# A change to a kernel

A Trainium2 kernel in Tile for eight cores. Each change is traced through the code before it is run; then its result is given, and at the end why.

## The inputs

From the reference program:

~~~python
kernel_name = 'mk_adaln_ffn_d1_seqx_r4_d3d012'
_drawn_inputs = setup_float32
def setup_float32(seed: int=0):
    np.random.seed(seed)
    _w = jnp.asarray
    def _rec_inputs():
        import jax
        import jax.numpy as jnp
        _rk = jax.random.key(0)
        x = -1.394e-06 + 0.9999 * jax.random.normal(jax.random.fold_in(_rk, 1), (4, 512, 512), jnp.float32)
        _lenS = 512 - jax.random.randint(jax.random.fold_in(_rk, 7), (4,), 0, max(1, 512 // 4) + 1, jnp.int32)
        _lenS2 = 512 - jax.random.randint(jax.random.fold_in(_rk, 8), (4,), 0, max(1, 512 // 4) + 1, jnp.int32)
        cond_2048 = -0.00499425 + 1.0058 * jax.random.normal(jax.random.fold_in(_rk, 11), (4, 512), jnp.float32)
        return (x, cond_2048)
    x, cond_2048 = _rec_inputs()
    def _L0_cond_setup():
        import jax, jax.numpy as jnp
        import numpy as np
        B, T, D = (16, 128, 512)
        key = jax.random.key(0)
        k0, k1, k2, k3 = jax.random.split(key, 4)
        scale = 1.0 / np.sqrt(D)
        return {'initial_state': jax.random.normal(k0, (B, D), jnp.float32), 'inputs': jax.random.normal(k1, (B, T, D), jnp.float32), 'W_ih': jax.random.normal(k2, (D, 3 * D), jnp.float32) * scale, 'W_hh': jax.random.normal(k3, (D, 3 * D), jnp.float32) * scale, 'b_ih': jnp.zeros((3 * D,), jnp.float32), 'b_hh': jnp.zeros((3 * D,), jnp.float32)}
    _L0_cond_all = _L0_cond_setup()
    _L0_cond_in = {k: v for k, v in _L0_cond_all.items() if k in ('W_ih', 'W_hh', 'b_ih', 'b_hh')}
    del _L0_cond_all
    def _L0_ffn_setup():
        import jax, jax.numpy as jnp
        import numpy as np
        B, T, D, E, H = (4, 512, 512, 4, 2048)
        TOPK = 2
        CAPACITY_FACTOR = 1
        key = jax.random.key(0)
        k0, k1, k2, k3 = jax.random.split(key, 4)
        x = jax.random.normal(k0, (B, T, D), dtype=jnp.float32)
        Wg = jax.random.normal(k1, (D, E), dtype=jnp.float32) * 0.02
        bg = jnp.zeros((E,), dtype=jnp.float32)
        W1 = jax.random.normal(k2, (E, D, H), dtype=jnp.float32) * (1.0 / np.sqrt(D))
        W2 = jax.random.normal(k3, (E, H, D), dtype=jnp.float32) * (1.0 / np.sqrt(H))
        return {'x': x, 'Wg': Wg, 'bg': bg, 'W1': W1, 'W2': W2}
    _L0_ffn_all = _L0_ffn_setup()
    _L0_ffn_in = {k: v for k, v in _L0_ffn_all.items() if k in ('Wg', 'bg', 'W1', 'W2')}
    del _L0_ffn_all
    return {'x': x, 'cond_2048': cond_2048, 'L0_cond_W_ih': _L0_cond_in['W_ih'], 'L0_cond_W_hh': _L0_cond_in['W_hh'], 'L0_cond_b_ih': _L0_cond_in['b_ih'], 'L0_cond_b_hh': _L0_cond_in['b_hh'], 'L0_ffn_Wg': _L0_ffn_in['Wg'], 'L0_ffn_bg': _L0_ffn_in['bg'], 'L0_ffn_W1': _L0_ffn_in['W1'], 'L0_ffn_W2': _L0_ffn_in['W2']}
def setup_float32(seed=0):
    import zlib
    import numpy as np
    out = dict(_drawn_inputs(seed))
    spreads = {'L0_cond_b_ih': (0.0, 0.1), 'L0_cond_b_hh': (0.0, 0.1), 'L0_ffn_bg': (0.0, 0.1)}
    factors = {'cond_2048': 3.948}
    for name, (base, spread) in spreads.items():
        noise = np.random.default_rng([zlib.crc32(name.encode()), seed]).standard_normal(out[name].shape)
        drawn = base * np.exp(spread * noise) if base else spread * noise
        out[name] = jnp.asarray(drawn.astype(out[name].dtype))
    for name, factor in factors.items():
        out[name] = (out[name] * factor).astype(out[name].dtype)
    return out
def setup_inputs():
    return {k: jnp.asarray(v).astype(jnp.bfloat16) for k, v in setup_float32(0).items()}
~~~

## The kernel

This version passes the check below.

~~~python
from contextlib import ExitStack
from concourse import mybir, bass
import concourse.tile as tile
from concourse.replica_groups import get_cc_xor_peer_info
BF = mybir.dt.bfloat16
F32 = mybir.dt.float32
AF = mybir.ActivationFunctionType
OP = mybir.AluOpType
AX = mybir.AxisListType
ALL = [list(range(8))]
L = 8
C = 64 // L
W = 16
M = 3
LEAD = W + M
NT = 88
NQ = NT // L
NCOL = 4 * C
E = 4
PIECES = ((0, 256), (256, 256))
NQP = len(PIECES)
CAP = 112
TOL = 512 * 4 * 8 * 2.0 ** -18
NEG = -1.0e30
PE_ORDER = "gn1 gr0 gz0 gr1 gt0 gn0 s0A s1A r0A r1A s1B s0B n0A r0B n1A n0B r1B z0B z0A n1B gz1 z1B i0 z1A gt1 i1"
SPLIT = "0A 0B 1A"
PE_FIRST = "gr1 gt0 gt1 gn1 r1A r1B n1A n1B gz0 z0A gr0 r0A r0B gn0 n0A n0B z0B gz1 z1A z1B i0 i1"
ACT_ORDER = "R0 R1 Z0 T0 Z1 T1"
DVE_ORDER = "m0 m1 y0 q0 y1 h0 q1 h1"
POOL_ORDER = "b0 b1 c0 f1 c1 f0"
NEEDS = {"R0": "r0A r0B s0A s0B", "R1": "r1A r1B s1A s1B", "Z0": "z0A z0B", "Z1": "z1A z1B", "T0": "i0", "T1": "i1",
         "b0": "Z0", "b1": "Z1", "m0": "R0 n0A n0B", "m1": "R1 n1A n1B", "i0": "m0 gt0", "i1": "m1 gt1", "y0": "Z0", "y1": "Z1",
         "q0": "T0 Z0", "q1": "T1 Z1", "h0": "q0 y0", "h1": "q1 y1", "f0": "q0 y0", "f1": "q1 y1", "c0": "h0", "c1": "h1",
         "d0": "R0", "d1": "R1",
         **{"s" + u + h: "gr" + u for u in "01" for h in "AB"},
         **{p + u + h: "g" + p + u for p in "rnz" for u in "01" for h in "AB"}}
def order(emit, *lists):
    lists = [(i, l.split()) for i, l in enumerate(lists)]
    done = set()
    todo = {o for _, l in lists for o in l}
    while any(l for _, l in lists):
        for i, l in lists:
            if l and all(n in done or n not in todo for n in NEEDS.get(l[0], "").split()):
                o = l.pop(0)
                done.add(o)
                emit(o, i)
                break
        else:
            raise ValueError("the lists cannot be merged")
def input_shard_spec():
    return {}
def kernel(tc, ins, outs):
    nc = tc.nc
    out = outs[0]
    x, cond = ins["x"], ins["cond_2048"]
    w1d, w2d = ins["L0_ffn_W1"], ins["L0_ffn_W2"]
    pid = nc.sync.partition_id()
    with ExitStack() as es:
        cst = es.enter_context(tc.sbuf_pool(name="cst", bufs=1))
        gsb = ExitStack()
        gp = gsb.enter_context(tc.sbuf_pool(name="gp", bufs=1))
        asb = ExitStack()
        ap_ = asb.enter_context(tc.sbuf_pool(name="ap", bufs=1))
        wih = [ap_.tile([128, 4, 512], BF, name=f"wih{g}") for g in range(3)]
        whh = [gp.tile([128, 4, 512], BF, name=f"whh{g}") for g in range(3)]
        xtok = ap_.tile([NT, 4, 512], BF, name="xtok")
        ET = mybir.EngineType
        ms = ExitStack()
        ms.enter_context(tc.manual_schedule(engines={ET.Activation, ET.DVE, ET.PE, ET.Pool, ET.SP}))
        xres = cst.tile([128, 2, 512], BF, name="xres")
        xr = x.rearrange("b t d -> t b d")
        for arm in tc.SwitchCoreId([ET.SP]):
            t0 = arm.logical % 8 * 64 - LEAD
            lo, hi = max(-t0, 0), min(512 - t0, NT)
            for a_, b_ in ((lo, hi), (0, lo), (hi, NT)) if hi - lo < NT else ((0, 64), (64, NT)):
                if a_ < b_:
                    t = (t0 + a_) % 512
                    nc.sync.dma_start(out=xtok[a_:b_], in_=xr[t:t + b_ - a_])
        rows = ap_.tile([40, 128], BF, name="rows")
        nc.scalar.dma_start(out=rows[0:12], in_=ins["L0_cond_b_ih"].rearrange("(j p) -> j p", p=128))
        nc.scalar.dma_start(out=rows[12:24], in_=ins["L0_cond_b_hh"].rearrange("(j p) -> j p", p=128))
        nc.scalar.dma_start(out=rows[24:40], in_=cond.rearrange("b (k p) -> (b k) p", p=128))
        wg8 = cst.tile([128, 4, 8], BF, name="wg8")
        wg = wg8[:, :, 0:E]
        bg8 = cst.tile([1, 8], BF, name="bg8")
        nc.gpsimd.memset(wg8[:], 0.0)
        nc.gpsimd.memset(bg8[:], NEG)
        bg = cst.tile([128, E], BF, name="bg")
        for g in (1, 2, 0):
            nc.sync.dma_start(out=wih[g][:], in_=ins["L0_cond_W_ih"].rearrange("(k p) n -> p k n", p=128)[:, :, g * 512:(g + 1) * 512])
        for g in (0, 2, 1):
            nc.sync.dma_start(out=whh[g][:], in_=ins["L0_cond_W_hh"].rearrange("(k p) n -> p k n", p=128)[:, :, g * 512:(g + 1) * 512])
        nc.sync.dma_start(out=bg8[:, 0:E], in_=ins["L0_ffn_bg"][:].unsqueeze(0))
        nc.sync.dma_start(out=wg, in_=ins["L0_ffn_Wg"].rearrange("(k p) e -> p k e", p=128))
        nc.sync.dma_start(out=bg[:], in_=ins["L0_ffn_bg"][:].unsqueeze(0).broadcast_to([128, E]))
        w1 = [cst.tile([128, 4, 2048], BF, name=f"w1_{e}") for e in range(E)]
        w2 = [cst.tile([128, 16, 512], BF, name=f"w2_{e}") for e in range(E)]
        for b in range(4):
            nc.sync.dma_start(out=xres[b % 2 * 64:b % 2 * 64 + 64, b // 2, :], in_=x[b, bass.ds(pid * 64, 64), :])
        for e in range(E):
            nc.sync.dma_start(out=w1[e][:], in_=w1d[e].rearrange("(k p) h -> p k h", p=128))
            nc.sync.dma_start(out=w2[e][:], in_=w2d[e].rearrange("(c p) d -> p c d", p=128))
        ones = cst.tile([128, 128], F32, name="ones")
        oneb = cst.tile([128, 128], BF, name="oneb")
        ident = cst.tile([128, 128], BF, name="ident")
        nc.vector.memset(oneb[:], 1.0)
        nc.vector.memset(ones[:], 1.0)
        nc.gpsimd.affine_select(out=ident[:], in_=ones[:], pattern=[[-1, 128]], compare_op=OP.is_equal, fill=0.0, base=0, channel_multiplier=1)
        pm = cst.tile([128, 8], F32, name="pm")
        nc.vector.memset(pm[:], 0.0)
        nc.vector.memset(pm[:, 0:1], 1.0)
        pid_v = nc.vector.partition_id()
        is0 = cst.tile([128, 1], F32, name="is0")
        big = cst.tile([128, 1], F32, name="big")
        nc.vector.tensor_copy(is0[:], pm[:, bass.ds(pid_v, 1)])
        nc.vector.tensor_scalar(out=big[:], in0=is0[:], scalar1=1.0e30, scalar2=None, op0=OP.mult)
        froz = cst.tile([128, NT], F32, name="froz")
        nc.vector.memset(froz[:], 0.0)
        nc.vector.tensor_copy(froz[:, 0:LEAD], big[:].broadcast_to([128, LEAD]))
        iot = cst.tile([128, CAP], BF, name="iot")
        nc.gpsimd.iota(iot[:], pattern=[[1, CAP]], base=0, channel_multiplier=0, allow_small_or_imprecise_dtypes=True)
        rme = cst.tile([24, 8], F32, name="rme")
        nc.gpsimd.iota(rme[:], pattern=[[-1, 8]], base=0, channel_multiplier=1, allow_small_or_imprecise_dtypes=True)
        s24 = cst.tile([24, 8], F32, name="s24")
        s24b = cst.tile([24, 8], F32, name="s24b")
        sel24 = cst.tile([24, 8, 128], BF, name="sel24")
        nc.gpsimd.tensor_scalar(out=s24[:], in0=rme[:], scalar1=0.0, scalar2=None, op0=OP.is_equal)
        for v in (8.0, 16.0):
            nc.gpsimd.tensor_scalar(out=s24b[:], in0=rme[:], scalar1=v, scalar2=None, op0=OP.is_equal)
            nc.gpsimd.tensor_add(s24[:], s24[:], s24b[:])
        nc.gpsimd.tensor_copy(sel24[:], s24[:].unsqueeze(2).broadcast_to([24, 8, 128]))
        identf = cst.tile([128, 128], F32, name="identf")
        nc.gpsimd.affine_select(out=identf[:], in_=ones[:], pattern=[[-1, 128]], compare_op=OP.is_equal, fill=0.0, base=0, channel_multiplier=1)
        kp = cst.tile([128, 6, 2, E], BF, name="kp")
        H = cst.tile([128, 4, 4, C, L], BF, name="H")
        hW = cst.tile([128, 4, NCOL], F32, name="hW")
        hL = cst.tile([128, 4, NCOL], F32, name="hL")
        hb = [gp.tile([128, 2, NCOL], BF, name=f"hb0{u}") for u in range(2)]
        hf = [gp.tile([128, 2, NCOL], F32, name=f"hf0{u}") for u in range(2)]
        bib = cst.tile([128, 24], BF, name="bib")
        bi, bh = bib[:, 0:12], bib[:, 12:24]
        h0 = cst.tile([128, 4, 4], BF, name="h0")
        bsum = cst.tile([128, 12], F32, name="bsum")
        bhn = gp.tile([128, 4, NCOL], BF, name="bhn")
        xT = ap_.tile([128, 4, 4, NT], BF, name="xT")
        gi = [[gp.tile([128, L, 2, 4, NQ], BF, name=f"gi{g}{u}") for u in range(2)] for g in range(3)]
        for u in range(2):
            nc.vector.memset(hf[u][:], 0.0)
        nc.scalar.preload_act_table(AF.Sigmoid)
        psA = gsb.enter_context(tc.psum_pool(name="psA", bufs=1))
        GI_BANKS = ("z0", "z1", "n0")
        with tc.psum_pool(name="pp", bufs=4) as pp, tc.psum_pool(name="pr_", bufs=1) as prw:
            gbank = [psA.tile([128, 512], F32, name="p" + n) for n in GI_BANKS]
            wm = gbank[0][:, 0:128]
            def busy(n):
                for _ in range(n):
                    nc.tensor.matmul(wm, oneb[:], oneb[:], start=True, stop=True)
            busy(31)
            prt = prw.tile([128, 40], BF, name="prt")
            nc.tensor.transpose(prt[:], rows[:], ident[0:40, 0:40])
            for b in range(4):
                pt = pp.tile([128, 4, NT], BF, name="pt")
                for k in range(4):
                    nc.tensor.transpose(pt[:, k, :], xtok[:, b, k * 128:(k + 1) * 128], ident[0:NT, 0:NT])
                if b % 2 == 0:
                    nc.scalar.activation(xT[:, :, b, :], pt[:], AF.Copy)
                else:
                    nc.vector.tensor_copy(xT[:, :, b, :], pt[:])
            nc.vector.tensor_copy(bib[:], prt[:, 0:24])
            nc.vector.tensor_copy(h0[:], prt[:, 24:40].rearrange("p (b k) -> p k b", b=4))
            nc.vector.tensor_copy(bsum[:], bi)
            nc.vector.tensor_add(bsum[:, 0:8], bsum[:, 0:8], bh[:, 0:8])
            nc.vector.tensor_copy(bhn[:], bh[:, 8:12].unsqueeze(2).broadcast_to([128, 4, NCOL]))
            n0 = W // L + 1
            for u in range(2):
                nc.vector.tensor_scalar(out=hf[u][:].rearrange("p k (b i) -> p k b i", b=4)[:, :, :, 0:n0],
                                        in0=h0[:, 2 * u:2 * u + 2].unsqueeze(3).broadcast_to([128, 2, 4, n0]), scalar1=is0[:], scalar2=None, op0=OP.mult)
        gs = [gp.tile([128, 8, C, M], F32, name=f"gs{u}") for u in range(2)]
        gt = [gp.tile([128, 8, C, M], F32, name=f"gt{u}") for u in range(2)]
        g0 = [gp.tile([128, 8, C], F32, name=f"g0{u}") for u in range(2)]
        gz = gp.tile([128, 8, C, M], F32, name="gz")
        lead = lambda g, u: gi[g][u][:, 0:M].rearrange("p r j b q -> p (j b) q r")[:, :, 0:C]
        kbi = lambda v: v.rearrange("p k (b i) -> p (k b) i", b=4)
        for i, j in enumerate((4, 5, 6, 7, 8, 9, 10, 11, 2, 3, 0, 1)):
            g, jj = j // 4, j % 4
            used = NT if i < 3 else M + W + 64
            u = jj // 2
            pg = gbank[i % 3][:, 0:4 * NT].rearrange("p (b q r) -> p b q r", b=4, q=NQ)
            for k in range(4):
                nc.tensor.matmul(pg.rearrange("p b q r -> p b (q r)")[:, :, 0:used], wih[g][:, k, jj * 128:(jj + 1) * 128], xT[:, k, :, 0:used], start=(k == 0), stop=(k == 3))
            dst = gi[g][u][:, :, jj % 2].rearrange("p r b q -> p b q r")
            if g == 1:
                nc.vector.scalar_tensor_tensor(out=dst, in0=pg, scalar=bsum[:, j:j + 1], in1=froz[:].rearrange("p (q r) -> p q r", r=L).unsqueeze(1).broadcast_to([128, 4, NQ, L]), op0=OP.add, op1=OP.add)
            elif j in (9, 11):
                nc.vector.tensor_scalar(out=dst, in0=pg, scalar1=bsum[:, j:j + 1], scalar2=None, op0=OP.add)
            else:
                nc.scalar.activation(dst, pg, AF.Identity, bias=bsum[:, j:j + 1])
            if g == 1 and j % 2:
                nc.scalar.activation(gs[u][:], lead(1, u), AF.Sigmoid)
                nc.gpsimd.tensor_mul(g0[u][:], gs[u][:, :, :, 0], kbi(hf[u][:]))
            if g == 2 and j % 2:
                eng = (nc.gpsimd, nc.vector)[u]
                nc.scalar.activation(gt[u][:], lead(2, u), AF.Tanh)
                if u:
                    eng.scalar_tensor_tensor(out=gt[u][:], in0=gs[u][:], scalar=1.0, in1=gt[u][:], op0=OP.subtract, op1=OP.mult)
                else:
                    eng.tensor_scalar(out=gz[:], in0=gs[u][:], scalar1=-1.0, scalar2=None, op0=OP.add)
                    eng.tensor_mul(gt[u][:], gz[:], gt[u][:])
                h = kbi(hf[u][:])
                for m in range(M):
                    if m:
                        eng.tensor_mul(g0[u][:], h, gs[u][:, :, :, m])
                    if m == M - 1:
                        eng.tensor_sub(kbi(hb[u][:]), g0[u][:], gt[u][:, :, :, m])
                    eng.tensor_sub(h, g0[u][:], gt[u][:, :, :, m])
        ms.close()
        asb.close()
        st = gsb.enter_context(tc.sbuf_pool(name="st", bufs=2))
        ps = gsb.enter_context(tc.psum_pool(name="ps", bufs=1))
        S = W + L
        v4 = lambda t: t.rearrange("p j (b i) -> p j b i", b=4)
        hs = [t[:] for t in hb]
        fs = [t[:] for t in hf]
        ms = ExitStack()
        ms.enter_context(tc.manual_schedule(engines={mybir.EngineType.Activation, mybir.EngineType.DVE, mybir.EngineType.PE, mybir.EngineType.Pool}))
        T = lambda n, dt: [st.tile([128, 2, NCOL], dt, name=f"{n}{u}")[:] for u in range(2)]
        for s in range(S):
            r_, q0 = (M + s) % L, (M + s) // L
            full = {n: (psA if n in GI_BANKS else ps).tile([128, 512], F32, name=f"p{n}") for n in [g + u for g in "rnzt" for u in "01"]}
            acc = {g: [full[g + u][:, 0:2 * NCOL].rearrange("p (k c) -> p k c", k=2) for u in "01"] for g in "rnzt"}
            rg, t1, nn, z, zh, q, hs2 = T("rg", F32), T("t1", BF), T("nn", F32), T("z", F32), T("zh", F32), T("q", BF), T("hb", BF)
            zb = T("zb", BF)
            if s == W - 1:
                fs2 = [hW[:, 2 * u:2 * u + 2] for u in range(2)]
            elif s == S - 1:
                fs2 = [hL[:, 2 * u:2 * u + 2] for u in range(2)]
            else:
                fs2 = T("hf", F32)
            hv = [H[:, 2 * u:2 * u + 2, :, :, s - W] for u in range(2)] if s >= W else None
            GI = {"r": 0, "z": 1, "t": 2}
            def emit(o, i):
                if o[0] == "d":
                    nc.tensor.matmul(full["r" + o[1]][:, 256:384], oneb[:], oneb[:], start=True, stop=True, skip_group_check=True)
                elif o[0] == "g":
                    g, u = o[1], int(o[2])
                    if g == "n":
                        nc.tensor.matmul(acc["n"][u], ident[:], bhn[:, 2 * u:2 * u + 2], start=True, stop=False, skip_group_check=True)
                    else:
                        nc.tensor.matmul(v4(acc[g][u]), ident[:], gi[GI[g]][u][:, r_, :, :, q0:q0 + C], start=True, stop=False, skip_group_check=True)
                elif o[0] in "rnzs":
                    u, kh = int(o[1]), "AB".index(o[2])
                    split = o[1:] in SPLIT.split() and s > 0 and o[0] in "rs"
                    if o[0] == "s" and not split:
                        return
                    src = (zbs if o[0] == "s" else qs if split else hs)[kh]
                    for j in (2 * u, 2 * u + 1):
                        for k in (2 * kh, 2 * kh + 1):
                            nc.tensor.matmul(acc["r" if o[0] == "s" else o[0]][u][:, j % 2, :], whh["rzn".index("r" if o[0] == "s" else o[0])][:, k, j * 128:(j + 1) * 128], src[:, k % 2, :],
                                             start=False, stop=(k == 3 and o[0] != "s"), skip_group_check=True)
                else:
                    u = int(o[1])
                    if o[0] == "i":
                        nc.tensor.matmul(acc["t"][u], ident[:], t1[u], start=False, stop=True, skip_group_check=True)
                    elif o[0] == "R":
                        nc.scalar.activation(rg[u], acc["r"][u], AF.Sigmoid)
                    elif o[0] == "Z":
                        nc.scalar.activation(z[u], acc["z"][u], AF.Sigmoid)
                    elif o[0] == "T":
                        nc.scalar.activation(nn[u], acc["t"][u], AF.Tanh, scale=-1.0)
                    elif o[0] == "m":
                        nc.vector.tensor_mul(t1[u], rg[u], acc["n"][u])
                    elif o[0] == "y":
                        (nc.vector, nc.gpsimd)[i - 2].tensor_mul(zh[u], z[u], fs[u])
                    elif o[0] == "f":
                        nc.gpsimd.tensor_add(fs2[u], zh[u], q[u])
                    elif o[0] == "b" and "AB"[u] in SPLIT and s < S - 1:
                        (nc.vector, nc.gpsimd)[i - 2].tensor_mul(zb[u], z[u], fs[u])
                    elif o[0] == "c" and W <= s < S - 1:
                        if i == 1:
                            nc.scalar.activation(hv[u], v4(hs2[u]), AF.Copy)
                        else:
                            nc.gpsimd.tensor_copy(hv[u], v4(hs2[u]))
                    elif o[0] == "q":
                        nc.vector.scalar_tensor_tensor(out=q[u], in0=z[u], scalar=1.0, in1=nn[u], op0=OP.subtract, op1=OP.mult)
                    elif o[0] == "h":
                        nc.vector.tensor_add(v4(hs2[u]) if s < S - 1 else hv[u], v4(zh[u]), v4(q[u]))
            order(emit, PE_ORDER if s else PE_FIRST, ACT_ORDER, DVE_ORDER, POOL_ORDER)
            hs, fs, zbs, qs = hs2, fs2, zb, q
        for _ in range(5):
            nc.tensor.matmul(full["r0"][:, 256:384], oneb[:], oneb[:], start=True, stop=True, skip_group_check=True)
        ms.close()
        gsb.close()
        fps = ExitStack()
        fp = fps.enter_context(tc.sbuf_pool(name="fp", bufs=1))
        ms = ExitStack()
        ms.enter_context(tc.manual_schedule(engines={ET.Activation, ET.DVE, ET.PE, ET.Pool, ET.SP}))
        bad = cst.tile([1, 1], mybir.dt.int32, name="bad")
        hL4 = hL[:].rearrange("p k (b i) -> p k b i", b=4)
        hW4 = hW[:].rearrange("p k (b i) -> p k b i", b=4)
        Hv = H[:].rearrange("p k b i s -> p k (b i s)")
        F = lambda n, sh, dt=F32: fp.tile(sh, dt, name=n)
        htok = [F(f"htok{g}", [128, 512], BF) for g in range(2)]
        key, dd, na, asg, prob, rs = (F(n, [128, 2, E]) for n in ("key", "dd", "na", "asg", "prob", "rs"))
        lrk = [[F(f"lrk{e}{g}", [128, 1]) for g in range(2)] for e in range(E)]
        pr2 = F("pr2", [128, 2, E])
        kT = F("kT", [24, 128], BF)
        mx = F("mx", [128, 2, 8])
        sm = F("sm", [128, 2])
        kS = F("kS", [1, E, 2, 128])
        S = [F(f"S{e}", [128, 2, CAP], BF) for e in range(E)]
        SpT = [F(f"SpT{e}", [CAP, 2, 128], BF) for e in range(E)]
        tokT = [[F(f"tokT{e}{u}", [128, 2, CAP], BF) for u in range(2)] for e in range(E)]
        h1 = [F(f"h1_{e}", [128, 16, CAP], BF) for e in range(E)]
        ks, wt, occ = (F(n, [CAP, E]) for n in ("ks", "wt", "occ"))
        nks = F("nks", [CAP, 1])
        cnt, w = ([F(f"{n}{e}", [CAP, 1]) for e in range(E)] for n in ("cnt", "w"))
        jl = F("jl", [128, 2, 128], BF)
        ev = F("ev", [128, 41])
        dj = F("dj", [128, 4, 4, C - 1])
        kbs = ExitStack()
        kbp = kbs.enter_context(tc.sbuf_pool(name="kbp", bufs=1))
        kB = [kbp.tile([CAP, 16, 128], F32, name=f"kB{e}") for e in range(E)]
        kD = nc.dram_tensor("kD", [8, 2 * E * 128], F32)
        pd = ExitStack()
        pda = pd.enter_context(tc.psum_pool(name="pda", bufs=1))
        pdb_ = ExitStack()
        pdb = pdb_.enter_context(tc.psum_pool(name="pdb", bufs=1))
        pl = pdb.tile([128, 2, 8], F32, name="pl")
        lg = pl[:, :, 0:E]
        ptg = [pda.tile([128, 2, CAP], F32, name=f"ptg{u}") for u in range(2)]
        def busy(n):
            for _ in range(n):
                nc.tensor.matmul(ptg[0][:].rearrange("p k c -> p (k c)")[:, 0:128], oneb[:], oneb[:], start=True, stop=True)
        for g in range(2):
            nc.tensor.matmul(pl[:, g, :], oneb[0:1, :], bg8[:], start=True, stop=False)
            for k in range(4):
                nc.tensor.matmul(pl[:, g, :], Hv[:, k, g * 128:(g + 1) * 128], wg8[:, k, :], start=False, stop=(k == 3))
        for g in range(2):
            nc.vector.max(out=mx[:, g, :], in_=pl[:, g, :])
        nc.vector.tensor_add(sm[:], mx[:, :, 0], mx[:, :, 1])
        nc.vector.tensor_tensor(out=na[:], in0=lg, in1=mx[:, :, 1:2].broadcast_to([128, 2, E]), op=OP.is_lt)
        nc.vector.scalar_tensor_tensor(out=dd[:], in0=lg, scalar=2.0, in1=sm[:].unsqueeze(2).broadcast_to([128, 2, E]), op0=OP.mult, op1=OP.subtract)
        nc.vector.scalar_tensor_tensor(out=key[:], in0=na[:], scalar=NEG, in1=dd[:], op0=OP.mult, op1=OP.add)
        pk = pdb.tile([24, 128], BF, name="pk")
        ph = pdb.tile([128, 2, 4, 128], BF, name="ph")
        for g in range(2):
            for k in range(4):
                nc.tensor.transpose(ph[:, g, k, :], Hv[:, k, g * 128:(g + 1) * 128], ident[:])
        for g in range(2):
            nc.scalar.activation(htok[g][:], ph[:, g].rearrange("p k d -> p (k d)"), AF.Copy)
        nc.scalar.activation(prob[:], dd[:], AF.Sigmoid)
        nc.scalar.preload_act_table(AF.Gelu)
        nc.gpsimd.tensor_scalar(out=asg[:], in0=na[:], scalar1=-1.0, scalar2=1.0, op0=OP.mult, op1=OP.add)
        nc.gpsimd.tensor_copy(kp[:, 0], key[:])
        nc.gpsimd.tensor_sub(rs[:], key[:], kp[:, 0])
        nc.gpsimd.tensor_copy(kp[:, 1], rs[:])
        nc.gpsimd.tensor_sub(kp[:, 2], rs[:], kp[:, 1])
        nc.gpsimd.tensor_copy(kp[:, 3], asg[:])
        nc.gpsimd.tensor_mul(prob[:], prob[:], asg[:])
        nc.gpsimd.tensor_copy(kp[:, 4], prob[:])
        nc.gpsimd.tensor_sub(pr2[:], prob[:], kp[:, 4])
        nc.gpsimd.tensor_copy(kp[:, 5], pr2[:])
        busy(10)
        pbl = [pda.tile([128, 2, 2, 128], F32, name=f"pbl{i}") for i in range(2)]
        at = lambda e: pbl[0][:, e // 3] if e in (0, 3) else pbl[1][:, e - 1]
        def keys(e):
            if e == 0:
                for g in range(2):
                    nc.tensor.matmul(at(0)[:, g, :], key[:, g, 0:1].broadcast_to([128, 128]), identf[:], start=True, stop=True)
            else:
                for g in range(2):
                    nc.tensor.matmul(at(e)[:, g, :], sel24[:, g * E + e, :], kT[:], start=True, stop=True)
        def rank(e):
            for g in range(2):
                nc.vector.tensor_scalar(out=jl[:], in0=at(e), scalar1=key[:, g, e:e + 1], scalar2=None, op0=OP.is_gt, op1=OP.add, accum_out=lrk[e][g][:])
            for g in range(2):
                nc.vector.tensor_scalar(out=S[e][:, g, :], in0=iot[:], scalar1=lrk[e][g][:], scalar2=None, op0=OP.is_equal)
        def gather(e):
            for k in range(4):
                for g in range(2):
                    nc.tensor.matmul(ptg[k // 2][:, k % 2, :], htok[g][:, k * 128:(k + 1) * 128], S[e][:, g, :], start=(g == 0), stop=(g == 1))
            for u in range(2):
                if e == 0 and u == 0:
                    nc.scalar.activation(tokT[e][u][:], ptg[u][:], AF.Copy)
                else:
                    nc.vector.tensor_copy(tokT[e][u][:], ptg[u][:])
        def up(e, q):
            p = p1.tile([128, 4, CAP], F32, name="ph1")
            for c in range(4):
                for k in range(4):
                    c_ = 4 * q + c
                    nc.tensor.matmul(p[:, c, :], w1[e][:, k, c_ * 128:(c_ + 1) * 128], tokT[e][k // 2][:, k % 2, :], start=(k == 0), stop=(k == 3))
            nc.scalar.activation(h1[e][:, 4 * q:4 * q + 4, :], p[:], AF.Gelu)
        def slots():
            pks = pq.tile([CAP, E, 6], F32, name="pks")
            psT = pq.tile([CAP, E, 2, 128], BF, name="psT")
            for e in range(E):
                for g in range(2):
                    nc.tensor.matmul(pks[:, e], S[e][:, g, :], kp[:, :, g, e], start=(g == 0), stop=(g == 1))
            for e in range(E):
                for g in range(2):
                    nc.tensor.transpose(psT[:, e, g, :], S[e][:, g, :], ident[:])
            nc.vector.tensor_reduce(out=ks[:], in_=pks[:, :, 0:3], axis=AX.X, op=OP.add)
            nc.vector.tensor_reduce(out=wt[:], in_=pks[:, :, 4:6], axis=AX.X, op=OP.add)
            nc.vector.tensor_copy(occ[:], pks[:, :, 3])
            nc.vector.tensor_scalar(out=nks[:], in0=ks[:, 3:4], scalar1=-1.0, scalar2=None, op0=OP.mult)
            for e in range(E):
                nc.vector.tensor_copy(SpT[e][:], psT[:, e])
        def cut(e):
            if e < 3:
                nc.vector.tensor_scalar(out=kB[e][:], in0=kB[e][:], scalar1=ks[:, e:e + 1], scalar2=None, op0=OP.is_gt, op1=OP.add, accum_out=cnt[e][:])
            else:
                nc.scalar.activation(kB[e][:], kB[e][:], AF.Sign, bias=nks[:], accum_out=cnt[e][:])
            nc.gpsimd.tensor_scalar(out=cnt[e][:], in0=cnt[e][:], scalar1=511.5 if e < 3 else -1024.0, scalar2=None, op0=OP.is_lt)
            nc.gpsimd.tensor_mul(w[e][:], wt[:, e:e + 1], cnt[e][:])
            nc.gpsimd.tensor_mul(cnt[e][:], cnt[e][:], occ[:, e:e + 1])
            nc.gpsimd.tensor_mul(ev[0:CAP, 32 + e:33 + e], cnt[e][:], occ[:, e:e + 1])
        nc.gpsimd.memset(ev[:], 0.0)
        keys(0)
        busy(14)
        nc.tensor.transpose(pk[:], kp[:, 0:3].rearrange("p s g e -> p (s g e)"), ident[:])
        rank(0)
        nc.vector.tensor_copy(kT[:], pk[:])
        gather(0)
        for e in range(1, E):
            keys(e)
        pdb_.close()
        p1 = pd.enter_context(tc.psum_pool(name="p1", bufs=2))
        pq = pd.enter_context(tc.psum_pool(name="pq", bufs=1))
        rank(1)
        nc.scalar.activation(kS[:, 0:4:3], pbl[0][0:1], AF.Copy)
        nc.scalar.activation(kS[:, 1:3], pbl[1][0:1], AF.Copy)
        with tc.collective(replica_groups=ALL, shared_outs=[kD[:]], sems=1) as cc:
            (rv,) = cc.sems
            inc = cc.remote_dma_broadcast_einops(kD[:], kS[:].rearrange("o e g p -> o (e g p)"), remote_sem=rv, repeat="R o f -> S (R o) f")
            cc.wait_inc(rv, inc, acquire=[kD[:]])
        nc.gpsimd.tensor_copy(ev[:, 0:16].rearrange("p (k b) -> p k b", k=4), hL4[:, :, :, C - 1])
        nc.gpsimd.tensor_copy(ev[:, 16:32].rearrange("p (k b) -> p k b", k=4), hW4[:, :, :, 0])
        nc.gpsimd.tensor_sub(dj[:], hL4[:, :, :, 0:C - 1], hW4[:, :, :, 1:C])
        nc.gpsimd.tensor_add(ev[:, 36:40], asg[:, 0, :], asg[:, 1, :])
        kDv = kD[:].rearrange("r (e g p) -> e r (g p)", g=2, e=E)
        for e in range(E):
            nc.sync.dma_start(out=kB[e][:].rearrange("p (r g) k -> p r (g k)", g=2), in_=kDv[e].unsqueeze(0).broadcast_to([CAP, 8, 256]))
        up(0, 0)
        up(0, 1)
        gather(1)
        rank(2)
        up(0, 2)
        up(0, 3)
        rank(3)
        gather(2)
        up(1, 0)
        up(1, 1)
        gather(3)
        up(1, 2)
        slots()
        cut(0)
        up(1, 3)
        nc.vector.scalar_tensor_tensor(out=dj[:], in0=dj[:], scalar=1.0, in1=dj[:], op0=OP.mult, op1=OP.mult, accum_out=ev[:, 40:41])
        cut(1)
        cut(2)
        for e in (2, 3):
            for q in range(4):
                up(e, q)
        cut(3)
        kbs.close()
        late = fps.enter_context(tc.sbuf_pool(name="late", bufs=1))
        evA = late.tile([128, 8, 41], F32, name="evA")
        y = [late.tile([CAP, E, PIECES[q][1]], BF, name=f"y{q}") for q in range(NQP)]
        outl = [[late.tile([128, PIECES[q][1]], BF, name=f"outl{q}{g}") for g in range(2)] for q in range(NQP)]
        pd.close()
        p2 = fps.enter_context(tc.psum_pool(name="p2", bufs=3))
        po = fps.enter_context(tc.psum_pool(name="po", bufs=4))
        LQ, HW = NQP - 1, PIECES[-1][1] // 2
        ylast = [late.tile([CAP, HW], BF, name=f"ylast{h}") for h in range(2)]
        def down(q, after=None):
            for e in range(E):
                c0, n = PIECES[q]
                for h in range(2 if q == LQ and e == E - 1 else 1):
                    n_ = HW if q == LQ and e == E - 1 else n
                    dst = ylast[h][:] if n_ < n else y[q][:, e, :]
                    py = p2.tile([CAP, 512], F32, name="py")[:, 0:n_]
                    for c in range(16):
                        nc.tensor.matmul(py, h1[e][:, c, :], w2[e][:, c, c0 + h * n_:c0 + (h + 1) * n_], start=(c == 0), stop=(c == 15))
                    nc.vector.tensor_scalar(out=dst, in0=py, scalar1=w[e][:], scalar2=None, op0=OP.mult)
                if e == 0 and after:
                    after()
        def back(q):
            for g in range(2):
                pout = po.tile([128, 512], F32, name="pout")[:, 0:PIECES[q][1]]
                for e in range(E):
                    nc.tensor.matmul(pout, SpT[e][:, g, :], y[q][:, e, :], start=(e == 0), stop=(e == E - 1))
                nc.vector.tensor_add(outl[q][g][:], pout, xres[:, g, PIECES[q][0]:sum(PIECES[q])])
        def back_last():
            q, c0 = LQ, PIECES[-1][0]
            for g in range(2):
                pout = [po.tile([128, 512], F32, name="pout")[:, 0:HW] for h in range(2)]
                for h in range(2):
                    for e in range(E - 1):
                        nc.tensor.matmul(pout[h], SpT[e][:, g, :], y[q][:, e, h * HW:(h + 1) * HW], start=(e == 0), stop=False)
                for h in range(2):
                    nc.tensor.matmul(pout[h], SpT[E - 1][:, g, :], ylast[h][:], start=False, stop=True)
                    nc.vector.tensor_add(outl[q][g][:, h * HW:(h + 1) * HW], pout[h], xres[:, g, c0 + h * HW:c0 + (h + 1) * HW])
        down(0)
        with tc.collective(replica_groups=ALL, shared_outs=[evA[:]], sems=1) as cc:
            (rv,) = cc.sems
            inc = cc.remote_dma_broadcast_einops(evA[:], ev[:], remote_sem=rv, repeat="R p f -> S p R f")
            cc.wait_inc(rv, inc, acquire=[evA[:]])
        for q in range(1, NQP):
            down(q, lambda: back(q - 1))
        back_last()
        weigh(nc, tc, fp, evA, oneb, bad)
        recp = fps.enter_context(tc.sbuf_pool(name="recp", bufs=1))
        rec = [[recp.tile([128, 8, PIECES[q][1]], BF, name=f"rec{q}{g}") for g in range(2)] for q in range(NQP)]
        with tc.collective(replica_groups=ALL, shared_outs=[t[:] for l in rec for t in l], sems=2 * NQP) as cc:
            for arm in tc.SwitchCoreId([ET.Pool, ET.SP]):
                me = arm.logical % 8
                peer = get_cc_xor_peer_info(arm.logical, me, node_id_4=arm.node_id_4)
                for q in range(NQP):
                    for g in range(2):
                        for lo in (0, 64):
                            cc.remote_dma(rec[q][g][lo:lo + 64, me, :], outl[q][g][lo:lo + 64, :], remote_sem=cc.sems[2 * q + g],
                                          pid=peer.peer_pid, routing_id=peer.peer_routing_id, dma_engine_mask=peer.peer_dma_mask)
                if me == 0:
                    total = sum(get_cc_xor_peer_info(arm.logical + r, r, node_id_4=arm.node_id_4).peer_dma_mask.bit_count() for r in range(8))
                    for q in range(NQP):
                        for g in range(2):
                            cc.wait_inc(cc.sems[2 * q + g], 2 * total, acquire=[rec[q][g][:]])
                            for h in range(2):
                                nc.sync.dma_start(out=out[2 * g + h].rearrange("(r t) d -> t r d", r=8)[:, :, PIECES[q][0]:sum(PIECES[q])], in_=rec[q][g][64 * h:64 * h + 64])
        ms.close()
        fps.close()
        flag = nc.values_load(bad[0:1, 0:1], min_val=0, max_val=1)
        with tc.If(flag != 0):
            plain(tc, ins, out, ident, oneb, ones, bsum, bh, h0, wg, bg, w1, w2)
def weigh(nc, tc, fp, evA, oneb, bad):
    F = lambda n, sh, dt=F32: fp.tile(sh, dt, name=n)
    with tc.psum_pool(name="pf", bufs=1) as pf:
        djx = F("djx", [128, 8, 16])
        md = F("md", [128, 8])
        tal = F("tal", [128, 8, 9], BF)
        nc.gpsimd.memset(djx[:], 0.0)
        nc.gpsimd.tensor_sub(djx[:, 0:7], evA[:, 0:7, 0:16], evA[:, 1:8, 16:32])
        nc.gpsimd.tensor_copy(tal[:, :, 0:8], evA[:, :, 32:40])
        nc.gpsimd.tensor_mul(djx[:], djx[:], djx[:])
        nc.vector.tensor_reduce(out=md[:], in_=djx[:], axis=AX.X, op=OP.add)
        nc.vector.tensor_add(tal[:, :, 8], md[:], evA[:, :, 40])
        pf_ = pf.tile([1, 8, 9], F32, name="pf_")
        nc.tensor.matmul(pf_[:].rearrange("o r f -> o (r f)"), oneb[:, 0:1], tal[:].rearrange("p r f -> p (r f)"), start=True, stop=True)
        tt = F("tt", [1, 16])
        good = F("good", [1, 6])
        gm = F("gm", [1, 1])
        nc.vector.tensor_reduce(out=tt[:, 0:8], in_=pf_[:, :, 0:8].rearrange("o r f -> o f r"), axis=AX.X, op=OP.add)
        nc.vector.tensor_reduce(out=tt[:, 8:9], in_=pf_[:, :, 8], axis=AX.X, op=OP.max)
        nc.vector.tensor_reduce(out=tt[:, 9:10], in_=tt[:, 4:8], axis=AX.X, op=OP.add)
        nc.vector.tensor_scalar(out=tt[:, 4:8], in0=tt[:, 4:8], scalar1=512.0, scalar2=None, op0=OP.min)
        nc.vector.tensor_tensor(out=good[:, 0:4], in0=tt[:, 0:4], in1=tt[:, 4:8], op=OP.is_equal)
        nc.vector.tensor_scalar(out=good[:, 4:5], in0=tt[:, 8:9], scalar1=TOL, scalar2=None, op0=OP.is_le)
        nc.vector.tensor_scalar(out=good[:, 5:6], in0=tt[:, 9:10], scalar1=4096.0, scalar2=None, op0=OP.is_equal)
        nc.vector.tensor_reduce(out=gm[:], in_=good[:], axis=AX.X, op=OP.min)
        nc.vector.tensor_scalar(out=bad[:], in0=gm[:], scalar1=0.5, scalar2=None, op0=OP.is_lt)
def plain(tc, ins, out, ident, oneb, ones, bsum, bh, h0, wg, bg, w1, w2):
    nc = tc.nc
    x = ins["x"]
    with ExitStack() as es:
        sp = es.enter_context(tc.sbuf_pool(name="sp", bufs=1))
        hT = sp.tile([128, 4, 4, 512], BF, name="s_hT")
        with tc.sbuf_pool(name="sg", bufs=1) as sg, tc.psum_pool(name="sps", bufs=1) as sps:
            wi = sg.tile([128, 4, 1536], BF, name="s_wi")
            wh = sg.tile([128, 4, 1536], BF, name="s_wh")
            nc.sync.dma_start(out=wi[:], in_=ins["L0_cond_W_ih"].rearrange("(k p) n -> p k n", p=128))
            nc.sync.dma_start(out=wh[:], in_=ins["L0_cond_W_hh"].rearrange("(k p) n -> p k n", p=128))
            hb = sg.tile([128, 4, 4], BF, name="s_hb")
            hf = sg.tile([128, 4, 4], F32, name="s_hf")
            nc.vector.tensor_copy(hb[:], h0[:])
            nc.vector.tensor_copy(hf[:], h0[:])
            bhf = sg.tile([128, 4], F32, name="s_bhf")
            nc.vector.tensor_copy(bhf[:], bh[:, 8:12])
            bb = lambda v: v.unsqueeze(2).broadcast_to([128, 4, 4])
            with tc.For_i(0, 512, 1) as t:
                xt = sg.tile([128, 4, 4], BF, name="s_xt")
                for b in range(4):
                    nc.sync.dma_start(out=xt[:, :, b], in_=x[b, bass.ds(t, 1), :].rearrange("o (k p) -> p (o k)", p=128))
                P = [sps.tile([128, 4, 4], F32, name=f"s_p{i}") for i in range(4)]
                for i, g, src in ((0, 0, 2), (1, 1, 2), (2, 2, 0), (3, 2, 1)):
                    for j in range(4):
                        ops = [(wi, xt)] if src == 0 else [(wh, hb)] if src == 1 else [(wi, xt), (wh, hb)]
                        for o, (w, m) in enumerate(ops):
                            for k in range(4):
                                nc.tensor.matmul(P[i][:, j, :], w[:, k, (4 * g + j) * 128:(4 * g + j + 1) * 128], m[:, k, :],
                                                 start=(o == 0 and k == 0), stop=(o == len(ops) - 1 and k == 3))
                T = [sg.tile([128, 4, 4], F32, name=f"s_t{i}") for i in range(4)]
                for i, bias in ((0, bsum[:, 0:4]), (1, bsum[:, 4:8]), (2, bsum[:, 8:12]), (3, bhf[:])):
                    nc.vector.tensor_add(T[i][:], P[i][:], bb(bias))
                nc.scalar.activation(T[0][:], T[0][:], AF.Sigmoid)
                nc.scalar.activation(T[1][:], T[1][:], AF.Sigmoid)
                nc.vector.tensor_mul(T[3][:], T[3][:], T[0][:])
                nc.vector.tensor_add(T[3][:], T[3][:], T[2][:])
                nc.scalar.activation(T[3][:], T[3][:], AF.Tanh)
                nc.vector.tensor_mul(T[2][:], T[1][:], hf[:])
                nc.vector.scalar_tensor_tensor(out=T[0][:], in0=T[1][:], scalar=1.0, in1=T[3][:], op0=OP.subtract, op1=OP.mult)
                nc.vector.tensor_sub(hf[:], T[2][:], T[0][:])
                nc.vector.tensor_copy(hb[:], hf[:])
                nc.vector.tensor_copy(hT[:, :, :, bass.ds(t, 1)], hb[:].unsqueeze(3))
        hv = hT[:].rearrange("p k b t -> p k (b t)")
        NG = 16
        wgt = sp.tile([128, NG, E], F32, name="s_wgt")
        with tc.sbuf_pool(name="sr", bufs=1) as sr:
            lg = sr.tile([128, NG, E], F32, name="s_lg")
            key = sr.tile([128, NG, E], F32, name="s_key")
            asg = sr.tile([128, NG, E], F32, name="s_asg")
            kA = sr.tile([12, NG, 128], BF, name="s_kA")
            with tc.psum_pool(name="sl", bufs=1) as sl:
                pl = sl.tile([128, NG, E], F32, name="s_pl")
                for G in range(NG):
                    for k in range(4):
                        nc.tensor.matmul(pl[:, G, :], hv[:, k, G * 128:(G + 1) * 128], wg[:, k, :], start=(k == 0), stop=(k == 3))
                nc.vector.tensor_add(lg[:], pl[:], bg[:].unsqueeze(1).broadcast_to([128, NG, E]))
            c1 = sr.tile([128, NG], F32, name="s_c1")
            rnk = sr.tile([128, NG, E], F32, name="s_rnk")
            nc.vector.memset(rnk[:], 0.0)
            for e in range(E):
                for f in range(E):
                    if e != f:
                        nc.vector.tensor_tensor(out=c1[:], in0=lg[:, :, f], in1=lg[:, :, e], op=OP.is_ge if f < e else OP.is_gt)
                        nc.vector.tensor_add(rnk[:, :, e], rnk[:, :, e], c1[:])
            nc.vector.tensor_scalar(out=asg[:], in0=rnk[:], scalar1=1.5, scalar2=None, op0=OP.is_lt)
            al = sr.tile([128, NG, E], F32, name="s_al")
            sm = sr.tile([128, NG], F32, name="s_sm")
            nc.vector.tensor_mul(al[:], asg[:], lg[:])
            nc.vector.tensor_reduce(out=sm[:], in_=al[:], axis=AX.X, op=OP.add)
            nc.vector.scalar_tensor_tensor(out=key[:], in0=lg[:], scalar=2.0, in1=sm[:].unsqueeze(2).broadcast_to([128, NG, E]), op0=OP.mult, op1=OP.subtract)
            nc.scalar.activation(wgt[:], key[:], AF.Sigmoid)
            nc.vector.tensor_mul(key[:], key[:], asg[:])
            nc.vector.tensor_scalar(out=al[:], in0=asg[:], scalar1=1.0, scalar2=-NEG, op0=OP.subtract, op1=OP.mult)
            nc.vector.tensor_add(key[:], key[:], al[:])
            kp = sr.tile([128, NG, 3, E], BF, name="s_kp")
            nc.vector.tensor_copy(kp[:, :, 0], key[:])
            nc.vector.tensor_sub(al[:], key[:], kp[:, :, 0])
            nc.vector.tensor_copy(kp[:, :, 1], al[:])
            nc.vector.tensor_sub(kp[:, :, 2], al[:], kp[:, :, 1])
            with tc.psum_pool(name="sk", bufs=2) as sk:
                for G in range(NG):
                    pk = sk.tile([12, 128], BF, name="s_pk")
                    nc.tensor.transpose(pk[:], kp[:, G].rearrange("p s e -> p (s e)"), ident[:])
                    nc.vector.tensor_copy(kA[:, G, :], pk[:])
            idx = sr.tile([128, NG * 128], F32, name="s_idx")
            tix = sr.tile([128, NG], F32, name="s_tix")
            nc.gpsimd.iota(idx[:], pattern=[[1, NG * 128]], base=0, channel_multiplier=0, allow_small_or_imprecise_dtypes=True)
            nc.gpsimd.iota(tix[:], pattern=[[128, NG]], base=0, channel_multiplier=1, allow_small_or_imprecise_dtypes=True)
            rme = sr.tile([12, E], F32, name="s_rme")
            s12 = sr.tile([12, E], F32, name="s_s12")
            s12b = sr.tile([12, E], F32, name="s_s12b")
            sel12 = sr.tile([12, E, 128], BF, name="s_sel12")
            nc.gpsimd.iota(rme[:], pattern=[[-1, E]], base=0, channel_multiplier=1, allow_small_or_imprecise_dtypes=True)
            nc.vector.tensor_scalar(out=s12[:], in0=rme[:], scalar1=0.0, scalar2=None, op0=OP.is_equal)
            for v in (4.0, 8.0):
                nc.vector.tensor_scalar(out=s12b[:], in0=rme[:], scalar1=v, scalar2=None, op0=OP.is_equal)
                nc.vector.tensor_add(s12[:], s12[:], s12b[:])
            nc.vector.tensor_copy(sel12[:], s12[:].unsqueeze(2).broadcast_to([12, E, 128]))
            cg = sr.tile([128, NG, E], F32, name="s_cg")
            ce = sr.tile([128, NG, E], F32, name="s_ce")
            jk = sr.tile([128, NG * 128], BF, name="s_jk")
            before = sr.tile([128, NG * 128], BF, name="s_before")
            with tc.psum_pool(name="sb", bufs=1) as sb:
                for e in range(E):
                    pb = sb.tile([128, NG * 128], F32, name="s_pb")
                    for h in range(4):
                        nc.tensor.matmul(pb[:, h * 512:(h + 1) * 512], sel12[:, e, :], kA[:, 4 * h:4 * h + 4, :].rearrange("q g p -> q (g p)"), start=True, stop=True)
                    for G in range(NG):
                        nc.vector.tensor_scalar(out=jk[:], in0=pb[:], scalar1=key[:, G, e:e + 1], scalar2=None, op0=OP.is_gt, op1=OP.add, accum_out=cg[:, G, e:e + 1])
                        nc.vector.tensor_scalar(out=before[:], in0=idx[:], scalar1=tix[:, G:G + 1], scalar2=None, op0=OP.is_lt)
                        nc.vector.scalar_tensor_tensor(out=jk[:], in0=pb[:], scalar=key[:, G, e:e + 1], in1=before[:], op0=OP.is_equal, op1=OP.mult, accum_out=ce[:, G, e:e + 1])
            nc.vector.tensor_add(cg[:], cg[:], ce[:])
            nc.vector.tensor_scalar(out=cg[:], in0=cg[:], scalar1=511.5, scalar2=None, op0=OP.is_lt)
            nc.vector.tensor_mul(cg[:], cg[:], asg[:])
            nc.vector.tensor_mul(wgt[:], wgt[:], cg[:])
        xf = x.rearrange("b t d -> (b t) d")
        of = out.rearrange("b t d -> (b t) d")
        with tc.sbuf_pool(name="sf", bufs=1) as sf, tc.psum_pool(name="sfp", bufs=2) as sfp, tc.psum_pool(name="sfq", bufs=1) as sfq:
            with tc.For_i(0, NG, 1) as G:
                xg = sf.tile([128, 512], BF, name="s_xg")
                nc.sync.dma_start(out=xg[:], in_=xf[bass.ds(G * 128, 128), :])
                wc = sf.tile([128, 1, E], F32, name="s_wc")
                nc.vector.tensor_copy(wc[:], wgt[:, bass.ds(G, 1), :])
                acc = sf.tile([128, 512], F32, name="s_acc")
                nc.vector.tensor_copy(acc[:], xg[:])
                hg = sf.tile([128, 4, 128], BF, name="s_hg")
                nc.vector.tensor_copy(hg[:], hv[:, :, bass.ds(G * 128, 128)])
                for e in range(E):
                    h1 = sf.tile([128, 16, 128], BF, name="s_h1")
                    for q in range(4):
                        ph = sfp.tile([128, 4, 128], F32, name="s_ph")
                        for c in range(4):
                            for k in range(4):
                                c_ = 4 * q + c
                                nc.tensor.matmul(ph[:, c, :], w1[e][:, k, c_ * 128:(c_ + 1) * 128], hg[:, k, :], start=(k == 0), stop=(k == 3))
                        nc.scalar.activation(h1[:, 4 * q:4 * q + 4, :], ph[:], AF.Gelu)
                    py = sfq.tile([128, 512], F32, name="s_py")
                    for c in range(16):
                        nc.tensor.matmul(py, h1[:, c, :], w2[e][:, c, :], start=(c == 0), stop=(c == 15))
                    nc.vector.scalar_tensor_tensor(out=acc[:], in0=py, scalar=wc[:, 0, e:e + 1], in1=acc[:], op0=OP.mult, op1=OP.add)
                og = sf.tile([128, 512], BF, name="s_og")
                nc.vector.tensor_copy(og[:], acc[:])
                nc.sync.dma_start(out=of[bass.ds(G * 128, 128), :], in_=og[:])
~~~

## The check

Each version is built for the chip and then run in the instruction-level simulator with its race detector on. The run must end, and the outputs must be finite and agree with the reference within bounds. A version can fail by a data race, a semaphore race, a deadlock, NaN or inf, wrong values, a read of memory that it has not written, or a refusal by the build. The simulator fills memory that was never written with NaN and refuses most reads of bytes that still belong to an earlier tile. Tile gives a tile its slot at its first write; tiles of one tag take their slots in the order in which the code first writes them, while other ready work may be reordered; a deadlock over slots is found when the kernel is built. The race detector takes semaphore waits and drains, with what follows from them, as order. Queue order serves between TensorE's matmuls and transposes, except in the row-tile case below; on another engine it does not order a compute instruction's write after an earlier compute instruction's read, whatever the distance. It also counts as data races, when nothing orders them, two engines on one PSUM bank and 32-partition quadrant, reads included; two matmuls from different row tiles of one tiling mode into one bank and quadrant; and two Pool instructions in which different Q7 cores both read or both write the same 16 partitions, the cores being counted from each operand's start partition. A wait on an engine's compute instruction covers its earlier compute instructions. Most reads of SBUF or PSUM bytes last written under another tensor's name are refused, padding included.

## Change 1, to the kernel above

~~~diff
--- before.py
+++ after.py
@@ -553,6 +553,12 @@
         nc.vector.tensor_reduce(out=tt[:, 0:8], in_=pf_[:, :, 0:8].rearrange("o r f -> o f r"), axis=AX.X, op=OP.add)
         nc.vector.tensor_reduce(out=tt[:, 8:9], in_=pf_[:, :, 8], axis=AX.X, op=OP.max)
         nc.vector.tensor_reduce(out=tt[:, 9:10], in_=tt[:, 4:8], axis=AX.X, op=OP.add)
+        tt2 = F("tt2", [1, 16])
+        nc.vector.tensor_copy(tt2[:], tt[:])
+        dbgm = nc.dram_tensor("dbgM", [1, 16], F32)
+        nc.sync.dma_start(out=dbgm[:], in_=tt2[:])
+        dbge = nc.dram_tensor("dbgE", [128, 8, 41], F32)
+        nc.sync.dma_start(out=dbge[:], in_=evA[:])
         nc.vector.tensor_scalar(out=tt[:, 4:8], in0=tt[:, 4:8], scalar1=512.0, scalar2=None, op0=OP.min)
         nc.vector.tensor_tensor(out=good[:, 0:4], in0=tt[:, 0:4], in1=tt[:, 4:8], op=OP.is_equal)
         nc.vector.tensor_scalar(out=good[:, 4:5], in0=tt[:, 8:9], scalar1=TOL, scalar2=None, op0=OP.is_le)
~~~

### Trace

1. The diff has a single hunk, in `weigh`, after the reduce into `tt[:, 9:10]`.
   - `tt2 = F("tt2", [1, 16])` adds an SBUF tile of 64 bytes on one partition in pool `fp`, under its own tag.
   - `nc.vector.tensor_copy(tt2[:], tt[:])` reads all 16 fp32 columns of `tt` and writes 16 columns of `tt2`.
   - `dbgm` is a DRAM tensor [1, 16], filled by a DMA on the sync queue from `tt2`.
   - `dbge` is a DRAM tensor [128, 8, 41], filled by a DMA on the sync queue from `evA`.
   - No PSUM bank, explicit semaphore or existing index is altered.

2. Operands of the copy. Source and destination are both fp32 in SBUF, shape [1, 16], one tensor input, both at partition 0. VectorE may read and write SBUF. The shapes agree. Nothing is illegal in the instruction itself.

3. Who writes `tt` before this copy? The tile is `tt = F("tt", [1, 16])`, so each row holds 64 bytes. The writers in front of the copy are:
   - `tensor_reduce(out=tt[:, 0:8], ...)`, columns 0 to 7, bytes 0 to 31;
   - `tensor_reduce(out=tt[:, 8:9], ...)`, column 8, bytes 32 to 35;
   - `tensor_reduce(out=tt[:, 9:10], in_=tt[:, 4:8], ...)`, column 9, bytes 36 to 39.

   The total is 10 columns, 40 bytes. No memset of `tt` stands anywhere in `weigh`, unlike `djx`, which has `nc.gpsimd.memset(djx[:], 0.0)`. Columns 10 to 15, bytes 40 to 63, have no writer under that name.

4. Does a later line fill columns 10 to 15? The only later write to the tile is `out=tt[:, 4:8]` with the `min` against 512. The other later accesses read `tt[:, 0:4]`, `tt[:, 4:8]`, `tt[:, 8:9]` and `tt[:, 9:10]`. In the version before the change every read stays inside columns 0 to 9, so the unwritten tail was harmless there. The copy is the first access that reaches column 10.

5. What lies in those 24 bytes? `fp` is opened after `gsb.close()` and `asb.close()`, so its space may reuse that of `gp`, `ap` or `st`. If it does, the bytes last belonged to another tensor's name and the read is refused. If the address was never used, the simulator's NaN fill is there. Both cases are a read of memory that this tile has not written. The exact address cannot be formed from the printed lines and does not matter to the finding.

6. Could the unwritten columns reach an output as NaN first? `tt2` goes only to `dbgM`; `good`, `gm` and `bad` are computed from written columns of `tt`. So the final `out` would keep its values. The fault is the read itself, on core and schedule alike, since `weigh` runs unconditionally on every core.

7. Ordering of the new copy with its neighbours on VectorE. It follows the write of `tt[:, 9:10]` and precedes the write of `tt[:, 4:8]`. The Trainium skill's VectorE page warns that the DRAIN does not make a same-engine read after write safe without a semaphore. Tile tracks RAW and WAR through tile accesses and emits the waits, so the copy is ordered both ways; manual scheduling fixes the order of instructions, and the dependences remain tracked.

8. The `dbgM` DMA reads `tt2[:]`, a full write by the copy, and waits on VectorE through the same tracking. Source [1, 16] and destination [1, 16] match, both fp32, which suits a DMA issued from SP: the skill's DMA page confines casts and accumulates to GpSimd, and this DMA does neither.

9. The `dbgE` DMA reads `evA[:]`, [128, 8, 41]. Is every column there written? `ev` is [128, 41] and begins with `nc.gpsimd.memset(ev[:], 0.0)`, so the padding partitions of columns 32 to 35 hold zeros. The broadcast `"R p f -> S p R f"` sends all 41 columns from each of the eight ranks, and `cc.wait_inc(rv, inc, acquire=[evA[:]])` stands before `weigh`. The read is covered. No later line writes `evA`, and the DMA is ordered before the release of `late`.

10. Space: `tt2` adds 64 bytes before padding, in a pool whose large `kbp` neighbours were closed before `late` opened. The growth is small. The DRAM tensors are allocated as `kD` is, with distinct names, and nobody reads them.

11. Weighing. The DMAs, the ordering and the operands close. One fault stands and is certain on every schedule: the full-width `tensor_copy` reads columns 10 to 15 of `tt`, of which only 0 to 9 are written. The forecast is a refusal of that read as unwritten or foreign bytes, met at the copy before either debug DMA matters; a report of NaN on the way is the less likely label for the same event.

Verdict before the run: it reads memory that it has not written, or goes out of bounds (chance of passing: 4 in 100).

### Result

The version read memory that it had not written, or went out of bounds.

~~~text
concourse.bass_interp.WorkerFailure: Worker process crashed during simulation: 1 (exit code 1), 2 (exit code 1), 3 (exit code 1), 4 (exit code 1), 5 (exit code 1), 6 (exit code 1), 7 (exit code 1)
Worker 1 raised RuntimeError: Attempt to read data for sbuf tensor tt_4957 (id: 562) accessed memory that's potentially conflicting with
- q1_3934 (line 226, id: 470)
(The other workers' errors are in this exception's `raised`, and on stderr.)
~~~

## Trying a fix

Steps 3 to 5 of the trace found this fault. The refused read of `tt_4957` (id 562) is the new `tensor_copy(tt2[:], tt[:])` at columns 10 to 15; the foreign bytes are those of `q1_3934` (line 226, id 470), a tile of pool `st`. The copy must read only the ten written columns.

~~~diff
--- before.py
+++ after.py
@@ -554,7 +554,7 @@
         nc.vector.tensor_reduce(out=tt[:, 8:9], in_=pf_[:, :, 8], axis=AX.X, op=OP.max)
         nc.vector.tensor_reduce(out=tt[:, 9:10], in_=tt[:, 4:8], axis=AX.X, op=OP.add)
-        tt2 = F("tt2", [1, 16])
-        nc.vector.tensor_copy(tt2[:], tt[:])
-        dbgm = nc.dram_tensor("dbgM", [1, 16], F32)
+        tt2 = F("tt2", [1, 10])
+        nc.vector.tensor_copy(tt2[:], tt[:, 0:10])
+        dbgm = nc.dram_tensor("dbgM", [1, 10], F32)
         nc.sync.dma_start(out=dbgm[:], in_=tt2[:])
         dbge = nc.dram_tensor("dbgE", [128, 8, 41], F32)
~~~

The copy now reads columns 0 to 9 of `tt`, all written by the three reduces, and writes all of `tt2`; the DMA moves [1, 10] to [1, 10] in fp32. The dump of `evA` follows its acquire and covers columns that `ev` fully writes. The remaining risk is something the stopped run never reached: the two DRAM tensors nobody reads, or the new DMAs on the sync queue. Values of `bad` and `out` are untouched, so a pass is likely. Chance of passing: 90 in 100.

The patched version passed the check.

The run confirms the cause: with the copy cut to the ten written columns, the version passes with both DMAs and both DRAM tensors in place. The patched version was not run on a chip. The patch cures the fault, since the unwritten bytes are no longer read. It gives up six columns of the dump that never held a value of `tt`. The pass compares the outputs and does not show what `dbgM` and `dbgE` hold.

## Why change 1 failed

The rule, from the check's text: most reads of SBUF or PSUM bytes last written under another tensor's name are refused, padding included. The rule holds inside a tile's own shape too: most reads of columns that the tile never wrote, over bytes that another tensor wrote last, are refused.

In the passing kernel every read of `tt` stays within the columns that the reduces write, so the tail was harmless there.

A chip would likely only copy stale bytes into `dbgM`, which nothing reads, and `out` would keep its values (not run). This is a checker objection.

The trace in hindsight. The forecast was right. Step 3 decided it, by counting the written columns against the full-width copy; step 4 closed the way out by finding no later writer. The result settles step 5, which left open whether the bytes had an earlier owner: they did, so the never-used NaN case drops out. Step 6 said every core: the message lists workers 1 to 7, which are cores 0 to 6, and does not show worker 8, so for core 7 it rests on the code. The failing run stopped at the copy of step 7, before the DMAs of steps 8 and 9. The patched version keeps the copy, narrowed, and both DMAs, and it passed, which agrees with the ordering and operands that those steps traced. Of step 10, the failing build had already accepted the added tile and DRAM tensors, since the failure came only in simulation.

To carry over. When a debug copy takes a whole tile that the kernel had only read in slices, count which columns are written before it; if an unwritten tail lies over an earlier tensor's bytes, the copy's read is refused.
